# A change to a kernel

A Trainium2 kernel in raw Bass. Each change is traced through the code before it is run; then its result is given, and at the end why.

## The inputs

From the reference program:

~~~python
kernel_name = 'mk_flamingo_gated_d1_seqx_r4_39e51c'
~~~

The reference program's inputs, by name, type and shape:

~~~text
x: float32 [8, 256, 512]
ctx_2048: float32 [8, 256, 512]
g_xattn: float32 [1]
g_ffn: float32 [1]
L0_xattn_ssm_kernel: float32 [32, 512]
L0_xattn_D: float32 [32]
L0_ffn_gate_w: float32 [16, 512]
L0_ffn_w1: float32 [16, 352, 512]
L0_ffn_w2: float32 [16, 512, 352]
L0_ffn_w3: float32 [16, 352, 512]
L0_ffn_sw1: float32 [704, 512]
L0_ffn_sw2: float32 [512, 704]
L0_ffn_sw3: float32 [704, 512]
~~~

## The kernel

This version passes the check below. Parts that the changes do not touch are left out, as marked.

~~~python
from contextlib import ExitStack
from dataclasses import dataclass
import concourse.bass as bass
from concourse import mybir
F32 = mybir.dt.float32
F32R = mybir.dt.float32r
BF16 = mybir.dt.bfloat16
I32 = mybir.dt.int32
U32 = mybir.dt.uint32
ALU = mybir.AluOpType
ACT = mybir.ActivationFunctionType
AX = mybir.AxisListType
P = 128
BATCH, HEADS, HD, L = 8, 32, 8, 512
ROWS = BATCH * HEADS * HD
TILES = ROWS // P
BLOCKS = L // P
PAIRS = HD * (HD + 1) // 2
EXT = HD + HD // 2
GROUPS = 2 * BATCH
PRODROWS = 9
PROD_STEPS = 6
EXPERTS, INTER = 16, 352
SHARED = 2
W13 = BLOCKS * 2 * INTER
ICH = (INTER + P - 1) // P
IPAD = ICH * P
W2 = ICH * L
WROW = W13 + W2
HALF = W13 // 2
SLOT_TILES = (2 * ROWS + EXPERTS * (P - 1)) // P
SLOTS = SLOT_TILES + 1
KV_DVE = 1280
STAGE = SHARED * WROW // TILES
EPS = 1e-5
SKIP = 1 << 20
INFO = 6
FIELDS = 6
LEAD = 11
EVERY = 8
@dataclass(frozen=True)
class Unit:
    n: int
    routed: bool
    i: int
    half: int
    o: int
    @property
    def last(self):
        return self.routed or self.half == SHARED - 1
def phase_two():
    order, rest = [(False, j) for j in range(LEAD)], list(range(LEAD, TILES))
    for s in range(SLOT_TILES):
        order.append((True, s))
        if s % EVERY == EVERY - 1 and rest:
            order.append((False, rest.pop(0)))
    assert not rest
    units = []
    for o, (routed, i) in enumerate(order):
        for half in range(1 if routed else SHARED):
            units.append(Unit(len(units), routed, i, half, o))
    return order, units
ORDER, UNITS = phase_two()
FIRST_R = next(u.n for u in UNITS if u.routed)
N_UNITS = len(UNITS)
ROUTED_AT = {u.i: u.n for u in UNITS if u.routed}
class At:
    def __init__(self, b, a=0, i=None, n=1):
        self.a, self.b, self.i, self.n = (a, b, i, n) if i is not None else (0, b, None, 1)
    def __add__(self, k):
        return At(self.b + k, self.a, self.i, self.n)
    def __sub__(self, k):
        return self + (-k)
    def __mul__(self, k):
        return At(self.b * k, self.a * k, self.i, self.n)
    def half(self):
        assert self.a % 2 == 0
        return At(self.b // 2, self.a // 2, self.i, self.n)
    @property
    def odd(self):
        assert self.a % 2 == 0
        return self.b % 2
    def within(self, low, high):
        ends = {low <= self.b < high, low <= self.b + self.a * (self.n - 1) < high}
        assert len(ends) == 1
        return ends.pop()
    @property
    def v(self):
        return self.b if self.i is None else self.i * self.a + self.b
def wait(eng, sem, count):
    count = count if isinstance(count, At) else At(count)
    if count.i is None and count.b <= 0:
        return
    assert count.b > 0
    eng.wait_ge(sem, count.v)
def view(ap, offset, dims):
    return bass.AP(ap.tensor, ap.offset + offset, [list(ap.ap[0])] + dims)
def program(nc, x, ctx_ext, conv_rows, conv_d, gates, gate_w, weights, out):
    ctx = ExitStack()
    with ctx:
        def sem(name):
            return ctx.enter_context(nc.semaphore(name))
        def sem2(name):
            return [sem(name + "0"), sem(name + "1")]
        def sb(name, shape, dt=F32, stack=ctx):
            return stack.enter_context(nc.sbuf_tensor(name, shape, dt))
        def sb2(name, shape, dt=F32, stack=ctx):
            return [sb(name + "0", shape, dt, stack), sb(name + "1", shape, dt, stack)]
        kpad = [nc.dram_tensor(f"kpad_{n}", (HEADS, 640), F32, kind="Internal").ap() for n in ("hi", "lo")]
        t_rows = nc.dram_tensor("t_rows", (ROWS, L), F32, kind="Internal").ap()
        tT_rows = nc.dram_tensor("tT_rows", (ROWS, L), F32, kind="Internal").ap()
        toeplitz = [bass.AP(k.tensor, 0, [[2 * 640, TILES], [1, P], [640, 2], [1, L]]) for k in kpad]
        x_t = x.rearrange("(t p) l -> t p l", p=P)
        t_t = t_rows.rearrange("(t p) l -> t p l", p=P)
        tT_t = tT_rows.rearrange("(t p) l -> t p l", p=P)
        out_t = out.rearrange("(t p) l -> t p l", p=P)
        ps_conv = [ctx.enter_context(nc.psum_tensor(f"pair{n}", [P, 1024], F32)) for n in range(2)]
        bank = [ps_conv[n // 2][:, n % 2 * 512:n % 2 * 512 + 512] for n in range(4)]
        bank += [ctx.enter_context(nc.psum_tensor(f"bank{n}", [P, 512], F32))[:] for n in range(4, 8)]
        ps_o, ps_q, ps_t, ps_gate = bank[4], bank[5], bank[6], bank[7]
        ps_h, ps_ht, ps_y = [[bank[0], bank[1]], [bank[4], bank[5]]], bank[2], [bank[3], bank[7]]
        ps_rank, ps_total, ps_table = bank[4], bank[5], bank[7]
        ident = sb("ident", [P, P])
        small = sb("small", [P, 8])
        gts = sb("gts", [P, 2])
        hop = sb("hop", [P, 2])
        gw = sb("gw", [P, BLOCKS * EXPERTS])
        shared_hi = sb("shared_hi", [P, SHARED * WROW], F32R)
        shared_lo = sb("shared_lo", [P, SHARED * WROW], F32R)
        logits = sb("logits", [P, TILES * EXPERTS])
        slot_info = sb("slot_info", [P, 3 * SLOTS], I32)
        tile_info = sb("tile_info", [P, INFO * SLOTS], I32)
        own_row = sb("own_row", [P, TILES], I32)
        one = ExitStack()
        cx = sb2("cx", [P, BLOCKS * GROUPS * EXT], F32, one)
        xt = sb2("xt", [P, L], F32, one)
        xn = sb2("xn", [P, L], F32, one)
        stage = sb2("stage", [P, STAGE], F32, one)
        toep_hi, toep_lo = sb2("toep_hi", [P, 2 * L], F32R, one), sb2("toep_lo", [P, 2 * L], F32R, one)
        tT = sb2("tT", [P, L], F32, one)
        t1 = sb2("t1", [P, L], F32, one)
        x2 = sb2("x2", [P, L], F32, one)
        st1, st2 = sb2("st1_", [P, 6], F32, one), sb2("st2_", [P, 6], F32, one)
        mv1, mv2 = sb2("mv1_", [P, 3], F32, one), sb2("mv2_", [P, 3], F32, one)
        sd1, sd2 = sb2("sd1_", [P, 2], F32, one), sb2("sd2_", [P, 2], F32, one)
        kv = sb("kv", [P, BLOCKS * GROUPS * PAIRS], F32, one)
        kv_hi = sb2("kv_hi", [P, BLOCKS * GROUPS * PAIRS], F32R, one)
        kv_lo = sb2("kv_lo", [P, BLOCKS * GROUPS * PAIRS], F32R, one)
        xr = sb2("xr", [P, L], F32, one)
        q = sb2("q", [P, BLOCKS * GROUPS * EXT], F32, one)
        prod = sb2("prod", [P, PRODROWS * P], F32, one)
        krow = sb("krow", [HEADS, 640], F32, one)
        krow_hi, krow_lo = sb("krow_hi", [HEADS, 640], F32R, one), sb("krow_lo", [HEADS, 640], F32R, one)
        drow = sb("drow", [HEADS, 1], F32, one)
        one.close()
        tn = sb2("tn", [P, L])
        tT_hi = sb2("tT_hi", [P, L], F32R)
        tT_lo = sb2("tT_lo", [P, L], F32R)
        hid = sb2("hid", [P, IPAD])
        hT_hi = sb2("hT_hi", [P, IPAD], F32R)
        hT_lo = sb2("hT_lo", [P, IPAD], F32R)
        ys = sb2("ys", [P, L])
        w_hi = [sb("w_hi0", [P, WROW], F32R)]
        w_lo = [sb("w_lo0", [P, WROW], F32R)]
        route = ExitStack()
        io = sb("io", [P, P], F32, route)
        iob = sb("iob", [P, P], BF16, route)
        upper = sb("upper", [P, P], BF16, route)
        ones = sb("ones", [P, P], BF16, route)
        mx = sb("mx", [P, TILES, 8], F32, route)
        mi = sb("mi", [P, TILES, 8], U32, route)
        pick = sb("pick", [P, 2, TILES], F32, route)
        mask = [sb(f"mask{k}", [P, TILES, EXPERTS], F32, route) for k in range(2)]
        both = sb("both", [P, TILES, EXPERTS], BF16, route)
        lex = sb("lex", [P, TILES, EXPERTS + 1], F32, route)
        ssum = sb("ssum", [P, TILES], F32, route)
        wts = sb("wts", [P, 2, TILES], F32, route)
        wres = sb("wres", [P, 2 * TILES], F32, route)
        wpart = sb("wpart", [P, 3, 2 * TILES], BF16, route)
        cum = sb2("cum", [P, TILES, EXPERTS], F32, route)
        cmp = sb("cmp", [P, EXPERTS, TILES], F32, route)
        ntile = sb2("ntile", [P, EXPERTS], F32, route)
        ntile_own = sb("ntile_own", [P, EXPERTS], F32, route)
        slot = sb("slot", [P, 2 * TILES], F32, route)
        sloti = sb("sloti", [P, 3, 2 * TILES], I32, route)
        slotb = sb("slotb", [P, 2, 2 * TILES], BF16, route)
        prow = sb("prow", [P, 2 * TILES], BF16, route)
        trow = sb("trow", [P, 2 * TILES], BF16, route)
        place = sb("place", [P, 2 * TILES, P], BF16, route)
        field = sb("field", [P, 2 * TILES, FIELDS, SLOTS], BF16, route)
        tab = sb("tab", [P, FIELDS, SLOTS], F32, route)
        tcmp = sb("tcmp", [P, SLOTS, EXPERTS], F32, route)
        texp = sb("texp", [P, SLOTS + 1], F32, route)
        tmpf = sb("tmpf", [P, SLOTS], F32, route)
        tnum = sb("tnum", [P, SLOTS], F32, route)
        inum = sb("inum", [P, SLOTS], I32, route)
        route.close()
        w_hi.append(sb("w_hi1", [P, WROW], F32R))
        w_lo.append(sb("w_lo1", [P, WROW], F32R))
        raw = sb("raw", [P, 2 * WROW])
        gates_in = sem("gates_in")
        consts_in, kpad_in, kpad_ok, kpad_out = sem("consts_in"), sem("kpad_in"), sem("kpad_ok"), sem("kpad_out")
        setup_dve, setup_pool, gate_tanh = sem("setup_dve"), sem("setup_pool"), sem("gate_tanh")
        x_in, xr_in, ctx_in, toep_in, stage_in = (sem2(n) for n in ("x_in", "xr_in", "ctx_in", "toep_in", "stage_in"))
        stat1, std1, rstd1, xn_ok = sem("stat1"), sem("std1"), sem("rstd1"), sem("xn_ok")
        q_turned, q_ok, kv_ok = sem("q_turned"), sem("q_ok"), sem("kv_ok")
        kvh_ok, kvl_ok, kvl2_ok = sem("kvh_ok"), sem("kvl_ok"), sem("kvl2_ok")
        krowh_ok, krowl_ok = sem("krowh_ok"), sem("krowl_ok")
        conv_ok, prod_ok, summed = sem("conv_ok"), sem("prod_ok"), sem("summed")
        x2_ok, stat2, std2, rstd2, t_ok = sem("x2_ok"), sem("stat2"), sem("std2"), sem("rstd2"), sem("t_ok")
        t_turned, tT_ok, gate_ok, logits_ok = sem("t_turned"), sem("tT_ok"), sem("gate_ok"), sem("logits_ok")
        shi_ok, slo_ok = sem("shi_ok"), sem("slo_ok")
        x2_out, t_out, tT_out = sem2("x2_out"), sem2("t_out"), sem2("tT_out")
        rt, r_const, r_exp, r_count, r_table = sem("rt"), sem("r_const"), sem("r_exp"), sem("r_count"), sem("r_table")
        r_both, r_tiles, r_places, r_weights = sem("r_both"), sem("r_tiles"), sem("r_places"), sem("r_weights")
        r_fields, r_done = sem("r_fields"), sem("r_done")
        tn_in, row_in = sem2("tn_in"), sem2("row_in")
        tile_turned, tTh_ok, tTl_ok = sem("tile_turned"), sem("tTh_ok"), sem("tTl_ok")
        up_ok, silu_ok, hid_ok = sem("up_ok"), sem("silu_ok"), sem("hid_ok")
        hid_turned, hTh_ok, hTl_ok, down_ok = sem("hid_turned"), sem("hTh_ok"), sem("hTl_ok"), sem("down_ok")
        y_ok = sem("y_ok")
        raw_in = [sem2("rawA_in"), sem2("rawB_in"), sem2("rawC_in")]
        hi_ok = [sem("hiA_ok"), sem("hiB_ok"), sem("hiC_ok")]
        lo_ok = [sem("loA_ok"), sem("loB_ok"), sem("loC_ok")]
        added, hid_zero = sem2("added"), sem("hid_zero")
        PIECE = [(0, HALF), (HALF, W13), (W13, WROW)]
        block = ctx.enter_context(nc.Block())
        def pairs(eng, turn):
            for t in range(3):
                turn(At(t))
            n = (TILES - 4) // 2
            with eng.Fori(0, n) as i:
                for o in (3, 4):
                    turn(At(o, 2, i, n))
            turn(At(TILES - 1))
        FREE_H = 8
        def unit(n):
            return UNITS[n] if 0 <= n < N_UNITS else None
        def fills_at(n):
            u, out = unit(n), []
            if n == 0:
                out.append(2)
            if u and u.last:
                out.append(u.o + 3)
            return [o for o in out if o < len(ORDER)]
        def prepares_at(n):
            u = unit(n)
            out = [1] if n == 0 else [u.o + 2] if u and u.last else []
            return [o for o in out if o < len(ORDER)]
        def split_up_at(n):
            u = unit(n)
            if n == FIRST_R - 1:
                return 0
            return u.i + 1 if u and u.routed and u.i + 1 < SLOT_TILES else None
        def split_down_at(n):
            u = unit(n - 1)
            return u.i if u and u.routed else None
        def done_at(n):
            u = unit(n - 3)
            return u.o if u and u.last else None
        def tn_count(o):
            return 16 * sum(ORDER[k][0] == ORDER[o][0] for k in range(o % 2, o + 1, 2))
        def last_unit(o):
            return max((u.n for u in UNITS if u.o == o), default=-1)
        def half_of(eng, s):
            return eng.value_load(tile_info[0:1, s * INFO + 2:s * INFO + 3], min_val=0, max_val=WROW)
        def wait_raw(eng, n, s):
            eng.wait_ge(raw_in[n][(s - 1) % 2], 16 * ((s + 1) // 2 if s % 2 else s // 2 + 1))
        def form(eng, t):
            p = t.odd
            wait(eng, kvl2_ok, t)
            if t.within(1, 2):
                eng.wait_ge(kvl_ok, 1)
            wait(eng, ctx_in[p], (t.half() + 1) * 16)
            g, hb = BLOCKS * 2, HD * BATCH
            eng.tensor_tensor(view(kv[:], 0, [[PAIRS * BATCH, g], [hb, 4], [1, hb]]),
                              view(cx[p][:], 0, [[EXT * BATCH, g], [0, 4], [1, hb]]),
                              view(cx[p][:], 0, [[EXT * BATCH, g], [BATCH, 4], [1, hb]]),
                              ALU.mult).then_inc(kv_ok, 1)
            eng.tensor_tensor(view(kv[:], 4 * hb, [[PAIRS * BATCH, g], [1, hb // 2]]),
                              view(cx[p][:], 0, [[EXT * BATCH, g], [1, hb // 2]]),
                              view(cx[p][:], hb // 2, [[EXT * BATCH, g], [1, hb // 2]]),
                              ALU.mult).then_inc(kv_ok, 1)
        def h_bank(n):
            return ps_h[1 if n >= FREE_H and n % 2 else 0]
        def y_bank(o):
            return ps_y[0 if o < LEAD else o % 2]
        R_PICK = 2 + 2 * TILES
        R_EXP = R_PICK + 7
        NK = 2 * TILES
        def field_of(n_):
            return view(field[:], n_ * SLOTS, [[FIELDS * SLOTS, NK], [1, SLOTS]])
        @block.sync
        def _(sp):
# ... lines 295 to 304 left out
            sp.wait_ge(kpad_out, 32)
            shared_t = bass.AP(weights.tensor, EXPERTS * P * WROW, [[P * STAGE, TILES], [STAGE, P], [1, STAGE]])
            def load(t, which):
                p = t.odd
                if which == "toep":
                    for part, rows in ((toep_hi, toeplitz[0]), (toep_lo, toeplitz[1])):
                        sp.dma_start(part[p][:].bitcast(F32).rearrange("p (h c) -> p h c", h=2),
                                     rows[bass.ds(t.v, 1)].rearrange("x p h c -> (x p) h c")).then_inc(toep_in[p], 16)
                if which == "ctx":
                    sp.dma_start(cx[p][:], ctx_ext[bass.ds(t.v, 1)].rearrange("x p c -> (x p) c")).then_inc(ctx_in[p], 16)
                if which == "x":
                    sp.dma_start(xt[p][:], x_t[bass.ds(t.v, 1)].rearrange("x p c -> (x p) c")).then_inc(x_in[p], 16)
                if which == "xr":
                    sp.dma_start(xr[p][:], x_t[bass.ds(t.v, 1)].rearrange("x p c -> (x p) c")).then_inc(xr_in[p], 16)
                if which == "stage":
                    sp.dma_start(stage[p][:],
                                 shared_t[bass.ds(t.v, 1)].rearrange("x p c -> (x p) c")).then_inc(stage_in[p], 16)
            load(At(0), "toep")
            load(At(1), "ctx")
# ... lines 324 to 329 left out
            def store(t, which):
                p = t.odd
                to, src, ready, done = {"x2": (out_t, x2, x2_ok, x2_out), "t": (t_t, t1, t_ok, t_out),
                                        "tT": (tT_t, tT, tT_ok, tT_out)}[which]
                wait(sp, ready, t + 1)
                sp.dma_start(to[bass.ds(t.v, 1)].rearrange("x p c -> (x p) c"), src[p][:]).then_inc(done[p], 16)
            def turn(t):
                first, ahead = t.within(0, 1), not t.within(TILES - 2, TILES)
                if ahead:
                    wait(sp, kv_ok, (t + 1) * 2)
# ... lines 340 to 342 left out
                if not first:
                    store(t - 1, "x2")
                    if not t.within(TILES - 1, TILES):
                        load(t + 1, "xr")
                if ahead:
# ... lines 348 to 352 left out
                if ahead:
                    wait(sp, conv_ok, (t + 1) * 8)
                    load(t + 2, "toep")
            turn(At(0))
# ... lines 357 to 362 left out
            def load_rows(o):
                routed, j = ORDER[o]
                if not routed:
                    wait(sp, tTl_ok, o - 1)
                    sp.dma_start(tn[o % 2][:], tT_t[j]).then_inc(tn_in[o % 2], 16)
# ... lines 368 to 379 left out
            def info(s, field, most):
                return sp.value_load(tile_info[0:1, s * INFO + field:s * INFO + field + 1], min_val=0, max_val=most)
            LAST_ROW = (EXPERTS - 1) * P
            def load_next(s, pieces):
                row, new, half = info(s, 3, LAST_ROW), info(s, 4, 1), info(s, 5, WROW)
                for n_ in pieces:
                    a, b = PIECE[n_]
                    wait_raw(sp, n_, s)
                    wait(sp, lo_ok[n_], s)
                    sp.dma_start(raw[:, bass.ds(half + a, b - a)], weights[bass.ds(row, P), a:b],
                                 cond=(new > 0)).then_inc(raw_in[n_][s % 2], 16)
            for n in range(N_UNITS + 3):
# ... lines 392 to 394 left out
                if n == 16:
                    sp.wait_ge(r_done, 1)
                    row = info(0, 0, LAST_ROW)
                    for n_ in range(3):
                        a, b = PIECE[n_]
                        sp.dma_start(raw[:, a:b], weights[bass.ds(row, P), a:b]).then_inc(raw_in[n_][1], 16)
                    load_next(0, (0, 1, 2))
                if u and u.routed and u.i + 1 < SLOT_TILES - 1:
# ... lines 403 to 409 left out
        def _(act):
# ... lines 411 to 414 left out
            def std_x(t):
                wait(act, stat1, (t + 1) * 2)
                act.activation(sd1[t.odd][:, 0:1], mv1[t.odd][:, 1:2], ACT.Sqrt, bias=small[:, 0:1]).then_inc(std1, 1)
            def std_x2(t):
                wait(act, stat2, (t + 1) * 2)
                act.activation(sd2[t.odd][:, 0:1], mv2[t.odd][:, 1:2], ACT.Sqrt, bias=small[:, 0:1]).then_inc(std2, 1)
            def norm_x(t):
                p = t.odd
                wait(act, q_turned, t - 1)
                wait(act, rstd1, (t + 1) * 2)
                act.activation(xn[p][:], xt[p][:], ACT.Identity, bias=mv1[p][:, 2:3],
                               scale=sd1[p][:, 1:2]).then_inc(xn_ok, 1)
            def norm_x2(t):
                p = t.odd
                wait(act, t_out[p], t.half() * 16)
                wait(act, t_turned, t - 1)
                wait(act, rstd2, (t + 1) * 2)
                act.activation(t1[p][:], x2[p][:], ACT.Identity, bias=mv2[p][:, 2:3],
                               scale=sd2[p][:, 1:2]).then_inc(t_ok, 1)
            def q_copy(t):
                p = t.odd
                wait(act, prod_ok, (t - 1) * 4 * PROD_STEPS)
                wait(act, q_turned, t + 1)
                src = ps_q[:].rearrange("p (l c) -> p l c", l=BLOCKS)
                dst = q[p][:].rearrange("p (l c) -> p l c", l=BLOCKS)
                act.activation(dst[:, :, 0:P], src, ACT.Copy).then_inc(q_ok, 1)
                act.activation(dst[:, :, P:], src[:, :, 0:GROUPS * EXT - P], ACT.Copy).then_inc(q_ok, 1)
            def tT_copy(t):
                wait(act, t_turned, t + 1)
                wait(act, tT_out[t.odd], t.half() * 16)
                wait(act, gate_ok, t - 1)
                act.activation(tT[t.odd][:], ps_t[:], ACT.Copy).then_inc(tT_ok, 1)
            def split_kv_hi(t):
                p = t.odd
                wait(act, conv_ok, (t - 1) * 8)
                wait(act, kv_ok, (t + 1) * 2)
                act.activation(kv_hi[p][:], kv[:], ACT.Copy).then_inc(kvh_ok, 1)
            def split_shared(t):
                p = t.odd
                wait(act, stage_in[p], (t.half() + 1) * 16)
                act.activation(shared_hi[:, bass.ds(t.v * STAGE, STAGE)], stage[p][:], ACT.Copy).then_inc(shi_ok, 1)
            act.wait_ge(kpad_ok, 1)
            act.activation(krow_hi[:], krow[:], ACT.Copy).then_inc(krowh_ok, 1)
# ... lines 458 to 476 left out
            def tile_hi(o):
                routed, i = ORDER[o]
                if routed:
                    act.wait_ge(tile_turned, i + 1)
                    src = ps_t
                else:
                    act.wait_ge(tn_in[o % 2], tn_count(o))
                    wait(act, up_ok, last_unit(o - 2) + 1)
                    src = tn[o % 2]
                act.activation(tT_hi[o % 2][:], src[:], ACT.Copy).then_inc(tTh_ok, 1)
# ... lines 487 to 490 left out
            def weigh_out(o):
                routed, i = ORDER[o]
                act.wait_ge(down_ok, last_unit(o) + 1)
                wait(act, added[o % 2], o // 2 * 16)
                by = slot_info[:, 3 * i + 2:3 * i + 3].bitcast(F32) if routed else small[:, 2:3]
                act.activation(ys[o % 2][:], y_bank(o)[:], ACT.Copy, scale=by).then_inc(y_ok, 1)
            for n in range(N_UNITS + 3):
# ... lines 498 to 508 left out
                if (s := split_down_at(n)) is not None:
                    half = half_of(act, s)
                    wait_raw(act, 2, s)
                    if s >= 2:
                        act.wait_ge(down_ok, ROUTED_AT[s - 2] + 1)
                    act.activation(w_hi[s % 2][:, W13:WROW], raw[:, bass.ds(half + W13, W2)],
                                   ACT.Copy).then_inc(hi_ok[2], 1)
                if unit(n):
# ... lines 517 to 534 left out
        def _(dve):
# ... lines 536 to 538 left out
            dve.wait_ge(kpad_in, 32)
            dve.tensor_tensor(krow[:, P - 1:P], krow[:, P - 1:P], drow[:], ALU.add).then_inc(kpad_ok, 1)
            dve.wait_ge(krowh_ok, 1)
            dve.tensor_tensor(krow_lo[:], krow[:], krow_hi[:].bitcast(F32), ALU.subtract).then_inc(krowl_ok, 1)
            def stats(src, st, mv, ok, t):
                p = t.odd
                dve.bn_stats(st[p][:], src[p][:]).then_inc(ok, 1)
                wait(dve, ok, t * 2 + 1)
                dve.tensor_copy(hop[:, 1:2], hop[:, 0:1])
                dve.bn_aggr(mv[p][:, 0:2], st[p][:]).then_inc(ok, 1)
            def stats_x(t):
                wait(dve, x_in[t.odd], (t.half() + 1) * 16)
                stats(xt, st1, mv1, stat1, t)
            def scale_x(t):
                p = t.odd
                wait(dve, std1, t + 1)
                dve.reciprocal(sd1[p][:, 1:2], sd1[p][:, 0:1]).then_inc(rstd1, 1)
                wait(dve, rstd1, t * 2 + 1)
                dve.tensor_scalar(mv1[p][:, 2:3], mv1[p][:, 0:1], sd1[p][:, 1:2], -1.0,
                                  ALU.mult, ALU.mult).then_inc(rstd1, 1)
            def residual(t):
                p = t.odd
                wait(dve, x2_out[p], t.half() * 16)
                wait(dve, xr_in[p], (t.half() + 1) * 16)
                wait(dve, summed, (t + 1) * 4)
                dve.scalar_tensor_tensor(x2[p][:], ps_o[:], small[:, 1:2], xr[p][:],
                                         ALU.mult, ALU.add).then_inc(x2_ok, 1)
                wait(dve, x2_ok, t + 1)
                stats(x2, st2, mv2, stat2, t)
            def scale_x2(t):
                p = t.odd
                wait(dve, std2, t + 1)
                dve.reciprocal(sd2[p][:, 1:2], sd2[p][:, 0:1]).then_inc(rstd2, 1)
                wait(dve, rstd2, t * 2 + 1)
                dve.tensor_scalar(mv2[p][:, 2:3], mv2[p][:, 0:1], sd2[p][:, 1:2], -1.0,
                                  ALU.mult, ALU.mult).then_inc(rstd2, 1)
            def products(t, lb):
                par = lb % 2
                G, HB = GROUPS, HD * BATCH
                for h in range(2):
                    y = ps_conv[par][:, h * 512:h * 512 + 512]
                    qo = lb * GROUPS * EXT + h * BATCH
                    po = h * BATCH
                    qq, pp = q[t.odd][:], prod[par][:]
                    if h == 0:
                        wait(dve, summed, t * 4 + lb - 1)
                        if lb == 0:
                            wait(dve, q_ok, (t + 1) * 2)
                    wait(dve, conv_ok, t * 8 + 2 * lb + h + 1)
                    dve.tensor_tensor(view(pp, po, [[P + G, 4], [G, HD], [1, BATCH]]),
                                      view(y, 0, [[HB, 4], [BATCH, HD], [1, BATCH]]),
                                      view(qq, qo, [[0, 4], [G, HD], [1, BATCH]]), ALU.mult).then_inc(prod_ok, 1)
                    dve.tensor_tensor(view(pp, po + 5 * P, [[P, 3], [G, HD], [1, BATCH]]),
                                      view(y, HB, [[HB, 3], [BATCH, HD], [1, BATCH]]),
                                      view(qq, qo + G, [[G, 3], [G, HD], [1, BATCH]]), ALU.mult).then_inc(prod_ok, 1)
                    dve.tensor_tensor(view(pp, po + 8 * P, [[4 * G, 2], [G, 4], [1, BATCH]]),
                                      view(y, 4 * HB, [[0, 2], [BATCH, 4], [1, BATCH]]),
                                      view(qq, qo + 4 * G, [[4 * G, 2], [G, 4], [1, BATCH]]), ALU.mult).then_inc(prod_ok, 1)
            def split_first_kv():
                dve.wait_ge(kvh_ok, 1)
                dve.tensor_tensor(kv_lo[0][:, 0:KV_DVE], kv[:, 0:KV_DVE], kv_hi[0][:, 0:KV_DVE].bitcast(F32),
                                  ALU.subtract).then_inc(kvl_ok, 1)
            def logits_copy(t):
                wait(dve, gate_ok, t + 1)
                dve.tensor_scalar(logits[:, bass.ds(t.v * EXPERTS, EXPERTS)], ps_gate[:, 0:EXPERTS], 1.0, None,
                                  ALU.mult).then_inc(logits_ok, 1)
            form(dve, At(0))
            stats_x(At(0))
            dve.memset(prod[0][:], 0.0).then_inc(setup_dve, 1)
            scale_x(At(0))
            dve.memset(prod[1][:], 0.0).then_inc(setup_dve, 1)
            split_first_kv()
            dve.wait_ge(gate_tanh, 1)
            dve.wait_ge(setup_dve, 5)
            def turn(t):
                first, last = t.within(0, 1), t.within(TILES - 1, TILES)
                products(t, 0)
                if not first:
                    residual(t - 1)
                if not first and not t.within(1, 2):
                    logits_copy(t - 2)
                products(t, 1)
                if not first:
                    scale_x2(t - 1)
                if not last:
                    stats_x(t + 1)
                products(t, 2)
                if not last:
                    scale_x(t + 1)
                products(t, 3)
            pairs(dve, turn)
            def tile_lo(o):
                dve.wait_ge(tTh_ok, o + 1)
                src = ps_t if ORDER[o][0] else tn[o % 2]
                dve.tensor_tensor(tT_lo[o % 2][:], src[:], tT_hi[o % 2][:].bitcast(F32),
                                  ALU.subtract).then_inc(tTl_ok, 1)
# ... lines 635 to 638 left out
            dve.wait_ge(slo_ok, TILES)
            dve.wait_ge(conv_ok, 8 * TILES)
            dve.memset(hid[0][:, INTER:IPAD], 0.0).then_inc(hid_zero, 1)
            dve.memset(hid[1][:, INTER:IPAD], 0.0).then_inc(hid_zero, 1)
            dve.wait_ge(hid_zero, 2)
            count = [0]
            def did(ins):
                count[0] += 1
                ins.then_inc(rt, 1)
            def chain():
                dve.wait_ge(rt, count[0])
            E_, T_ = EXPERTS, TILES
            def pick_experts(tiles):
                for t in tiles:
                    did(dve.max(mx[:, t, :], logits[:, t * E_:(t + 1) * E_]))
                chain()
                for t in tiles:
                    did(dve.max_index(mi[:, t, :], mx[:, t, :], logits[:, t * E_:(t + 1) * E_]))
            def masks():
                chain()
# ... lines 659 to 662 left out
                for k in range(2):
                    did(dve.tensor_tensor(mask[k][:], view(io[:], 0, [[0, T_], [1, E_]]),
                                          view(pick[:, k, :], 0, [[1, T_], [0, E_]]), ALU.is_equal))
                did(dve.tensor_tensor(lex[:, :, 0:E_], logits[:].rearrange("p (t e) -> p t e", e=E_),
                                      view(mx[:], 0, [[8, T_], [0, E_]]), ALU.subtract))
                did(dve.tensor_tensor(lex[:, :, E_:E_ + 1], mx[:, :, 1:2], mx[:, :, 0:1], ALU.subtract))
                chain()
                did(dve.tensor_tensor(both[:], mask[0][:], mask[1][:], ALU.add))
                assert count[0] == R_EXP
                dve.wait_ge(rt, count[0])
                dve.tensor_copy(hop[:, 1:2], hop[:, 0:1]).then_inc(r_both, 1)
            def softmax_weights():
                dve.wait_ge(r_exp, 1)
                did(dve.tensor_reduce(ssum[:], lex[:, :, 0:E_], AX.X, ALU.add))
                chain()
                did(dve.reciprocal(ssum[:], ssum[:]))
# ... lines 679 to 693 left out
            def rows_of_experts():
                dve.wait_ge(r_count, 1)
                chain()
                did(dve.tensor_copy(cum[0][:], ps_total[:, 0:T_ * E_].rearrange("p (t e) -> p t e", e=E_)))
                for n_ in range(4):
                    d, src, dst = 1 << n_, cum[n_ % 2], cum[1 - n_ % 2]
                    chain()
                    did(dve.tensor_copy(dst[:, 0:d, :], src[:, 0:d, :]))
                    did(dve.tensor_tensor(dst[:, d:, :], src[:, d:, :], src[:, 0:T_ - d, :], ALU.add))
# ... lines 703 to 741 left out
            def tiles_of_choices():
                chain()
                dve.tensor_tensor(field_of(2), view(iob[:], 0, [[0, NK], [1, SLOTS]]),
                                  view(slotb[:, 0, :], 0, [[1, NK], [0, SLOTS]]), ALU.is_equal).then_inc(r_tiles, 1)
            def places(part):
                n, n0 = NK // 4, part * NK // 4
                dve.tensor_tensor(place[:, n0:n0 + n, :], view(iob[:], 0, [[0, n], [1, P]]),
                                  view(slotb[:, 1, :], n0, [[1, n], [0, P]]), ALU.is_equal).then_inc(r_places, 1)
# ... lines 750 to 778 left out
            def experts_behind():
                chain()
                did(dve.tensor_scalar(ntile[0][:], ntile_own[:], -64.0, 64.0, ALU.mult, ALU.add))
                did(dve.tensor_scalar(tnum[:], io[:, 0:SLOTS], float(P), None, ALU.mult))
                chain()
                did(dve.tensor_tensor(ntile[0][:], ntile[0][:], io[:, 0:E_], ALU.add))
                did(dve.tensor_tensor(tcmp[:], view(ntile[1][:], 0, [[0, SLOTS], [1, E_]]),
                                      view(tnum[:], 0, [[1, SLOTS], [0, E_]]), ALU.is_le))
                chain()
                did(dve.tensor_scalar(tcmp[:], tcmp[:], 64.0, None, ALU.mult))
            def next_experts():
                chain()
                did(dve.tensor_tensor(tcmp[:], tcmp[:], view(ntile[0][:], 0, [[0, SLOTS], [1, E_]]), ALU.add))
                chain()
                did(dve.tensor_reduce(tnum[:], tcmp[:], AX.X, ALU.min))
                chain()
                did(dve.tensor_scalar(texp[:, 1:], tnum[:], float(E_), None, ALU.is_lt))
                did(dve.tensor_scalar(ti[:, :, 3], tnum[:], float(E_ - 1), float(P), ALU.min, ALU.mult))
                chain()
                did(dve.tensor_tensor(ti[:, :, 4], texp[:, 1:], tmpf[:], ALU.mult))
# ... lines 799 to 816 left out
            def route(u):
                if u == 1:
                    logits_copy(At(TILES - 1))
                    dve.wait_ge(logits_ok, TILES)
                    dve.wait_ge(r_const, 1)
                    dve.memset(texp[:, 0:1], -1.0).then_inc(rt, 1)
# ... lines 823 to 853 left out
            for n in range(N_UNITS + 3):
                if (s := split_up_at(n)) is not None:
                    half = half_of(dve, s)
                    for n_ in (0, 1):
                        a, b = PIECE[n_]
                        dve.wait_ge(hi_ok[n_], s + 1)
                        dve.tensor_tensor(w_lo[s % 2][:, a:b], raw[:, bass.ds(half + a, b - a)],
                                          w_hi[s % 2][:, a:b].bitcast(F32), ALU.subtract).then_inc(lo_ok[n_], 1)
                if (s := split_down_at(n)) is not None:
                    half = half_of(dve, s)
                    dve.wait_ge(hi_ok[2], s + 1)
                    dve.tensor_tensor(w_lo[s % 2][:, W13:WROW], raw[:, bass.ds(half + W13, W2)],
                                      w_hi[s % 2][:, W13:WROW].bitcast(F32), ALU.subtract).then_inc(lo_ok[2], 1)
                if unit(n):
                    dve.wait_ge(silu_ok, n + 1)
                    dve.tensor_tensor(hid[n % 2][:, 0:INTER], hid[n % 2][:, 0:INTER], h_bank(n)[1][:, 0:INTER],
                                      ALU.mult).then_inc(hid_ok, 1)
                if unit(n - 1):
                    m = n - 1
                    dve.wait_ge(hTh_ok, m + 1)
                    dve.tensor_tensor(hT_lo[m % 2][:], ps_ht[:, 0:IPAD], hT_hi[m % 2][:].bitcast(F32),
                                      ALU.subtract).then_inc(hTl_ok, 1)
                for o in prepares_at(n):
                    tile_lo(o)
                route(n)
        @block.tensor
        def _(pe):
            pe.wait_ge(setup_pool, 2)
            def turn_rows(src, dst, ok):
                for c in range(BLOCKS):
                    last = pe.transpose(dst[:, c * P:(c + 1) * P], src[:, c * P:(c + 1) * P], ident[:])
                last.then_inc(ok, 1)
            def turn_q(t):
                wait(pe, q_ok, t * 2)
                wait(pe, xn_ok, t + 1)
                turn_rows(xn[t.odd], ps_q, q_turned)
            def turn_t(t):
                wait(pe, tT_ok, t)
                wait(pe, t_ok, t + 1)
                turn_rows(t1[t.odd], ps_t, t_turned)
            def gate(t):
                if t.within(0, 1):
                    pe.wait_ge(consts_in, 16)
                wait(pe, logits_ok, t)
                wait(pe, tT_ok, t + 1)
                for c in range(BLOCKS):
                    last = pe.matmul(ps_gate[:, 0:EXPERTS], tT[t.odd][:, c * P:(c + 1) * P],
                                     gw[:, c * EXPERTS:(c + 1) * EXPERTS], start=(c == 0), stop=(c == BLOCKS - 1))
                last.then_inc(gate_ok, 1)
            def conv(t, lb):
                p = t.odd
                n = BATCH * PAIRS
                for h in range(2):
                    if h == 0:
                        if lb == 0:
                            wait(pe, toep_in[p], (t.half() + 1) * 32)
                            if t.within(0, 1):
                                pe.wait_ge(kvl_ok, 1)
                            wait(pe, kvl2_ok, t + 1)
                        wait(pe, prod_ok, (t * 4 + lb - 1) * PROD_STEPS)
                    for mb in range(lb + 1):
                        d = lb - mb
                        o = (mb * 2 + h) * n
                        k = h * L + d * P
                        for m, (w, z) in enumerate(((toep_hi, kv_hi), (toep_hi, kv_lo), (toep_lo, kv_hi))):
                            mm = pe.matmul(ps_conv[lb % 2][:, h * 512:h * 512 + n], w[p][:, k:k + P], z[p][:, o:o + n],
                                           start=(mb == 0 and m == 0), stop=(mb == lb and m == 2))
                    mm.then_inc(conv_ok, 1)
            def sum_rows(t, lb):
                if lb == 0:
                    wait(pe, x2_ok, t)
                wait(pe, prod_ok, (t * 4 + lb + 1) * PROD_STEPS)
                for r in range(PRODROWS):
                    mm = pe.matmul(ps_o[:, lb * P:(lb + 1) * P], prod[lb % 2][:, r * P:(r + 1) * P], ident[:],
                                   is_transpose=True, start=(r == 0), stop=(r == PRODROWS - 1))
                mm.then_inc(summed, 1)
            turn_q(At(0))
            def turn(t):
                first, last = t.within(0, 1), t.within(TILES - 1, TILES)
                conv(t, 0)
                if not first and not t.within(1, 2):
                    gate(t - 2)
                if not first:
                    sum_rows(t - 1, 3)
                conv(t, 1)
                sum_rows(t, 0)
                conv(t, 2)
                sum_rows(t, 1)
                conv(t, 3)
                if not first:
                    turn_t(t - 1)
                if not last:
                    turn_q(t + 1)
                sum_rows(t, 2)
            pairs(pe, turn)
            gate(At(TILES - 2))
            sum_rows(At(TILES - 1), 3)
            def turn_tile(o):
                pe.wait_ge(row_in[o % 2], tn_count(o))
                wait(pe, tTl_ok, o)
                turn_rows(tn[o % 2], ps_t, tile_turned)
            def parts(hi, lo, whi, wlo):
                return (hi, whi), (hi, wlo), (lo, whi)
            def up(u):
                n = u.n
                wait(pe, hid_ok, n if n <= FREE_H else n - 1)
                if u.routed:
                    whi, wlo, f0 = w_hi[u.i % 2], w_lo[u.i % 2], 0
                    pe.wait_ge(lo_ok[0], u.i + 1)
                    pe.wait_ge(lo_ok[1], u.i + 1)
                else:
                    whi, wlo, f0 = shared_hi, shared_lo, u.half * WROW
                    pe.wait_ge(slo_ok, TILES)
                pe.wait_ge(tTl_ok, u.o + 1)
                for c in range(BLOCKS):
                    for k, (a, w) in enumerate(parts(tT_hi[u.o % 2], tT_lo[u.o % 2], whi, wlo)):
                        for n_, dst in enumerate(h_bank(n)):
                            f = f0 + (c * 2 + n_) * INTER
                            mm = pe.matmul(dst[:, 0:INTER], a[:, c * P:(c + 1) * P], w[:, f:f + INTER],
                                           start=(c == 0 and k == 0), stop=(c == BLOCKS - 1 and k == 2))
                mm.then_inc(up_ok, 1)
            def turn_hidden(n):
                wait(pe, hTl_ok, n)
                pe.wait_ge(hid_ok, n + 1)
                for c in range(ICH):
                    last = pe.transpose(ps_ht[:, c * P:(c + 1) * P], hid[n % 2][:, c * P:(c + 1) * P], ident[:])
                last.then_inc(hid_turned, 1)
            def down(u):
                n = u.n
                if u.routed:
                    whi, wlo, f0 = w_hi[u.i % 2], w_lo[u.i % 2], W13
                    pe.wait_ge(lo_ok[2], u.i + 1)
                else:
                    whi, wlo, f0 = shared_hi, shared_lo, u.half * WROW + W13
                if u.routed or u.half == 0:
                    wait(pe, y_ok, u.o if u.o <= LEAD else u.o - 1)
                first, last = u.routed or u.half == 0, u.last
                pe.wait_ge(hTl_ok, n + 1)
                for c in range(ICH):
                    for k, (a, w) in enumerate(parts(hT_hi[n % 2], hT_lo[n % 2], whi, wlo)):
                        mm = pe.matmul(y_bank(u.o)[:], a[:, c * P:(c + 1) * P], w[:, f0 + c * L:f0 + (c + 1) * L],
                                       start=(first and c == 0 and k == 0), stop=(last and c == ICH - 1 and k == 2))
                mm.then_inc(down_ok, 1)
            for n in range(N_UNITS + 3):
                if unit(n):
# ... lines 999 to 1010 left out
                if n == 3:
# ... lines 1012 to 1015 left out
                    pe.matmul(ps_rank[:, 0:TILES * EXPERTS], upper[:], flat, start=True, stop=True)
                    pe.matmul(ps_total[:, 0:TILES * EXPERTS], ones[:], flat, start=True, stop=True).then_inc(r_count, 1)
                if n == 14:
                    pe.wait_ge(r_fields, FIELDS - 1)
                    pe.wait_ge(r_places, 4)
                    for k in range(2 * TILES):
                        mm = pe.matmul(ps_table[:, 0:FIELDS * SLOTS], place[:, k, :],
                                       field[:, k, :, :].rearrange("p f s -> p (f s)"),
                                       start=(k == 0), stop=(k == 2 * TILES - 1))
                    mm.then_inc(r_table, 1)
        @block.gpsimd
        def _(pool):
            pool.iota(slot_info[:, 0:P].bitcast(F32), [[1, P]], base=0, channel_multiplier=-1,
                      allow_small_or_imprecise_dtypes=True).then_inc(setup_pool, 1)
            pool.wait_ge(setup_pool, 1)
            pool.tensor_scalar(ident[:], slot_info[:, 0:P].bitcast(F32), 0.0, None, ALU.is_equal).then_inc(setup_pool, 1)
            def split_shared(t):
                p = t.odd
                o = t * STAGE
                wait(pool, shi_ok, t + 1)
                pool.tensor_tensor(shared_lo[:, bass.ds(o.v, STAGE)], stage[p][:],
                                   shared_hi[:, bass.ds(o.v, STAGE)].bitcast(F32), ALU.subtract).then_inc(slo_ok, 1)
            def split_kv(t):
                wait(pool, kvh_ok, t + 1)
                a = KV_DVE if t.within(0, 1) else 0
                pool.tensor_tensor(kv_lo[t.odd][:, a:], kv[:, a:], kv_hi[t.odd][:, a:].bitcast(F32),
                                   ALU.subtract).then_inc(kvl2_ok, 1)
            split_kv(At(0))
            def turn(t):
                if not t.within(TILES - 1, TILES):
                    form(pool, t + 1)
                split_shared(t)
                if not t.within(TILES - 1, TILES):
                    split_kv(t + 1)
            pairs(pool, turn)
            pool.wait_ge(conv_ok, 8 * TILES)
            pool.wait_ge(summed, 4 * TILES)
            pool.wait_ge(gate_ok, TILES)
            pool.wait_ge(t_ok, TILES)
# ... lines 1055 to 1071 left out
            def gather(o):
                routed, i = ORDER[o]
                if not routed:
                    return
                if i == 0:
                    pool.wait_ge(r_done, 1)
                wait(pool, tTl_ok, o - 1)
                pool.indirect_dma_start(out=tn[o % 2][:], out_offset=None, in_=t_rows,
                                        in_offset=bass.IndirectOffsetOnAxis(ap=slot_info[:, 3 * i:3 * i + 1], axis=0),
                                        bounds_check=ROWS - 1, oob_is_err=False).then_inc(row_in[o % 2], 16)
            def add_out(o):
                routed, i = ORDER[o]
                rows = slot_info[:, 3 * i + 1:3 * i + 2] if routed else own_row[:, i:i + 1]
                pool.wait_ge(y_ok, o + 1)
                if o > 0:
                    pool.wait_ge(added[(o - 1) % 2], ((o - 1) // 2 + 1) * 16)
                pool.indirect_dma_start(out=out, out_offset=bass.IndirectOffsetOnAxis(ap=rows, axis=0),
                                        in_=ys[o % 2][:], in_offset=None, bounds_check=ROWS - 1, oob_is_err=False,
                                        compute_op=ALU.add).then_inc(added[o % 2], 16)
            for n in range(N_UNITS + 3):
                for o in fills_at(n):
# ... lines 1093 to 1101 left out
def kernel(**inputs):
# ... lines 1103 to 1105 left out
    def a(name):
        return np.asarray(inputs[name])
# ... lines 1108 to 1111 left out
    def up(w1, w3):
        w = np.stack([w1, w3], 1).reshape(-1, 2, INTER, BLOCKS, P)
        return w.transpose(0, 4, 3, 1, 2).reshape(-1, P, W13)
    def down(w2):
        w = np.zeros((w2.shape[0], IPAD, L), w2.dtype)
        w[:, :INTER] = w2.transpose(0, 2, 1)
        return w.reshape(-1, ICH, P, L).transpose(0, 2, 1, 3).reshape(-1, P, W2)
# ... lines 1119 to 1135 left out
    aps = [nc.dram_tensor(k, v.shape, mybir.dt.from_np(v.dtype), kind="ExternalInput").ap() for k, v in arrays.items()]
    aps.append(nc.dram_tensor("out_0", (ROWS, L), F32, kind="ExternalOutput").ap())
# ... lines 1138 to 1141 left out
~~~

## The check

Each version is built for the chip and then run in the instruction-level simulator with its race detector on. The run must end, and the outputs must be finite and agree with the reference within bounds. A version can fail by a data race, a semaphore race, a deadlock, NaN or inf, wrong values, a read of memory that it has not written, or a refusal by the build. The simulator fills memory that was never written with NaN and refuses most reads of bytes that still belong to an earlier tile.

## Change 1, to the kernel above

~~~diff
--- before.py
+++ after.py
@@ -18,7 +18,7 @@
 PAIRS = HD * (HD + 1) // 2
 EXT = HD + HD // 2
 GROUPS = 2 * BATCH
-PRODROWS = 9
+PRODROWS = 5
 PROD_STEPS = 6
 EXPERTS, INTER = 16, 352
 SHARED = 2
@@ -117,8 +117,9 @@
         ps_conv = [ctx.enter_context(nc.psum_tensor(f"pair{n}", [P, 1024], F32)) for n in range(2)]
         bank = [ps_conv[n // 2][:, n % 2 * 512:n % 2 * 512 + 512] for n in range(4)]
         bank += [ctx.enter_context(nc.psum_tensor(f"bank{n}", [P, 512], F32))[:] for n in range(4, 8)]
-        ps_o, ps_q, ps_t, ps_gate = bank[4], bank[5], bank[6], bank[7]
+        ps_o, ps_q, ps_t, ps_rows = bank[4], bank[5], bank[6], bank[7]
         ps_h, ps_ht, ps_y = [[bank[0], bank[1]], [bank[4], bank[5]]], bank[2], [bank[3], bank[7]]
+        gate_early, gate_late = ps_conv[1][:, 512 + L - EXPERTS:512 + L], bank[7][:, 0:EXPERTS]
         ps_rank, ps_total, ps_table = bank[4], bank[5], bank[7]
         ident = sb("ident", [P, P])
         small = sb("small", [P, 8])
@@ -149,6 +150,7 @@
         xr = sb2("xr", [P, L], F32, one)
         q = sb2("q", [P, BLOCKS * GROUPS * EXT], F32, one)
         prod = sb2("prod", [P, PRODROWS * P], F32, one)
+        rows = sb2("rows", [P, L], F32, one)
         krow = sb("krow", [HEADS, 640], F32, one)
         krow_hi, krow_lo = sb("krow_hi", [HEADS, 640], F32R, one), sb("krow_lo", [HEADS, 640], F32R, one)
         drow = sb("drow", [HEADS, 1], F32, one)
@@ -206,7 +208,7 @@
         q_turned, q_ok, kv_ok = sem("q_turned"), sem("q_ok"), sem("kv_ok")
         kvh_ok, kvl_ok, kvl2_ok = sem("kvh_ok"), sem("kvl_ok"), sem("kvl2_ok")
         krowh_ok, krowl_ok = sem("krowh_ok"), sem("krowl_ok")
-        conv_ok, prod_ok, summed = sem("conv_ok"), sem("prod_ok"), sem("summed")
+        conv_ok, prod_ok, rows_ok, summed = sem("conv_ok"), sem("prod_ok"), sem("rows_ok"), sem("summed")
         x2_ok, stat2, std2, rstd2, t_ok = sem("x2_ok"), sem("stat2"), sem("std2"), sem("rstd2"), sem("t_ok")
         t_turned, tT_ok, gate_ok, logits_ok = sem("t_turned"), sem("tT_ok"), sem("gate_ok"), sem("logits_ok")
         shi_ok, slo_ok = sem("shi_ok"), sem("slo_ok")
@@ -266,6 +268,8 @@
             return eng.value_load(tile_info[0:1, s * INFO + 2:s * INFO + 3], min_val=0, max_val=WROW)
         def wait_raw(eng, n, s):
             eng.wait_ge(raw_in[n][(s - 1) % 2], 16 * ((s + 1) // 2 if s % 2 else s // 2 + 1))
+        def ps_gate(t):
+            return gate_late if t.within(TILES - 1, TILES) else gate_early
         def form(eng, t):
             p = t.odd
             wait(eng, kvl2_ok, t)
@@ -588,19 +592,23 @@
                     dve.tensor_tensor(view(pp, po, [[P + G, 4], [G, HD], [1, BATCH]]),
                                       view(y, 0, [[HB, 4], [BATCH, HD], [1, BATCH]]),
                                       view(qq, qo, [[0, 4], [G, HD], [1, BATCH]]), ALU.mult).then_inc(prod_ok, 1)
-                    dve.tensor_tensor(view(pp, po + 5 * P, [[P, 3], [G, HD], [1, BATCH]]),
+                    if h == 0:
+                        wait(dve, rows_ok, t * 4 + lb)
+                    dve.tensor_tensor(view(ps_rows, po, [[P, 3], [G, HD], [1, BATCH]]),
                                       view(y, HB, [[HB, 3], [BATCH, HD], [1, BATCH]]),
                                       view(qq, qo + G, [[G, 3], [G, HD], [1, BATCH]]), ALU.mult).then_inc(prod_ok, 1)
-                    dve.tensor_tensor(view(pp, po + 8 * P, [[4 * G, 2], [G, 4], [1, BATCH]]),
+                    dve.tensor_tensor(view(ps_rows, po + 3 * P, [[4 * G, 2], [G, 4], [1, BATCH]]),
                                       view(y, 4 * HB, [[0, 2], [BATCH, 4], [1, BATCH]]),
                                       view(qq, qo + 4 * G, [[4 * G, 2], [G, 4], [1, BATCH]]), ALU.mult).then_inc(prod_ok, 1)
+                wait(dve, prod_ok, (t * 4 + lb + 1) * PROD_STEPS)
+                dve.tensor_tensor(rows[par][:], ps_rows, prod[par][:, 0:L], ALU.add).then_inc(rows_ok, 1)
             def split_first_kv():
                 dve.wait_ge(kvh_ok, 1)
                 dve.tensor_tensor(kv_lo[0][:, 0:KV_DVE], kv[:, 0:KV_DVE], kv_hi[0][:, 0:KV_DVE].bitcast(F32),
                                   ALU.subtract).then_inc(kvl_ok, 1)
             def logits_copy(t):
                 wait(dve, gate_ok, t + 1)
-                dve.tensor_scalar(logits[:, bass.ds(t.v * EXPERTS, EXPERTS)], ps_gate[:, 0:EXPERTS], 1.0, None,
+                dve.tensor_scalar(logits[:, bass.ds(t.v * EXPERTS, EXPERTS)], ps_gate(t), 1.0, None,
                                   ALU.mult).then_inc(logits_ok, 1)
             form(dve, At(0))
             stats_x(At(0))
@@ -897,7 +905,7 @@
                 wait(pe, logits_ok, t)
                 wait(pe, tT_ok, t + 1)
                 for c in range(BLOCKS):
-                    last = pe.matmul(ps_gate[:, 0:EXPERTS], tT[t.odd][:, c * P:(c + 1) * P],
+                    last = pe.matmul(ps_gate(t), tT[t.odd][:, c * P:(c + 1) * P],
                                      gw[:, c * EXPERTS:(c + 1) * EXPERTS], start=(c == 0), stop=(c == BLOCKS - 1))
                 last.then_inc(gate_ok, 1)
             def conv(t, lb):
@@ -922,9 +930,10 @@
             def sum_rows(t, lb):
                 if lb == 0:
                     wait(pe, x2_ok, t)
-                wait(pe, prod_ok, (t * 4 + lb + 1) * PROD_STEPS)
+                wait(pe, rows_ok, t * 4 + lb + 1)
                 for r in range(PRODROWS):
-                    mm = pe.matmul(ps_o[:, lb * P:(lb + 1) * P], prod[lb % 2][:, r * P:(r + 1) * P], ident[:],
+                    part = (rows if r < BLOCKS else prod)[lb % 2]
+                    mm = pe.matmul(ps_o[:, lb * P:(lb + 1) * P], part[:, r * P:(r + 1) * P], ident[:],
                                    is_transpose=True, start=(r == 0), stop=(r == PRODROWS - 1))
                 mm.then_inc(summed, 1)
             turn_q(At(0))
~~~

### Trace

1. Hunks in order.
- `PRODROWS` goes 9→5, so `prod` shrinks.
- Bank 7 becomes `ps_rows`. `gate_early` is bank 3, columns 496..511; `gate_late` is bank 7, columns 0..15.
- `rows`, two [P,512] F32 buffers, is added.
- Semaphore `rows_ok` is added.
- `ps_gate(t)` picks late for t=15 and early otherwise.
- `products` sends two of its three multiplies to bank 7, waits on `rows_ok` and `prod_ok`, then adds into `rows[par]`.
- `logits_copy` and `gate` use `ps_gate(t)`.
- `sum_rows` waits on `rows_ok` and reads four `rows` parts and one `prod` part.

2. Space: `prod` loses 2·4·512 = 4096 bytes per partition and `rows` adds 2·2048 = 4096. The net change is zero.

3. Does the new product layout keep the sum? The first multiply has step P+G = 144, four groups of 128, so it covers 0..559 inside the 640 columns. The old rows 5..7 land at bank 7 columns 0..383, and the old row 8 at 384..511 through `[[4 * G, 2], [G, 4], [1, BATCH]]`. With h=0 and h=1 all 512 columns are written before the add. Four old rows fold onto `prod[par][:, 0:L]`, and row 4 stays at 512..639. Five transposes then sum the same nine rows. The gaps in `prod` are zero from the memsets, ordered by `dve.wait_ge(setup_dve, 5)`.

4. Are the operands legal? The multiplies read `y` from PSUM and `q` from SBUF and write fp32 to PSUM. The add reads `ps_rows` from PSUM and `prod` from SBUF. Each has one PSUM tensor input, which the Trainium skill (PSUM) allows; it also requires 4-byte writes, and F32 meets that.

5. Is the add ordered on Vector? `wait(dve, prod_ok, (t * 4 + lb + 1) * PROD_STEPS)` asks for 6 at t=0, lb=0, for 150 at t=6, lb=0 and for 384 at t=15, lb=3. Six increments per block reach exactly these. The next bank 7 write waits for `rows_ok` at t*4+lb: 0, then 1, and 63 for the last block. That closes the overwrite hazard, including for the later read of `prod`.

6. Can `rows[par]` be overwritten while TensorE reads it? Before block k the first multiply waits for `summed` ≥ k−1, which is block k−2 with the same parity, and the add follows it. `sum_rows` waits for `rows_ok` ≥ k+1, and that add itself followed all six product completions. Both `rows` and `prod` row 4 are covered. No cycle appears: conv still depends on `prod_ok`, not on a later sum.

7. Do the gate columns overlap conv bytes? Conv width n is 8·36 = 288. Odd blocks write bank 3 columns 0..287, while the gate uses 496..511. The bytes are disjoint. The gate group completes before conv(t,1) starts, so accumulation bits do not mix two open groups, and a conv start clears bits but leaves the logits data.

8. Is bank access also ordered? The Trainium skill (PSUM) states that two engines on one bank and quadrant collide even at disjoint columns. Bank 3 therefore needs order between gate, conv, `products` and `logits_copy`. Take t=2. TensorE runs conv(2,0), gate(0), sum_rows(1,3), conv(2,1). Gate(0) waits for `logits_ok` 0, skipped, and `tT_ok` ≥ 1. Conv(2,0) before it waited for `prod_ok` ≥ (8−1)·6 = 42, so blocks 0..6 are finished. Block 7, products(1,3), is still free to run; its h=1 multiplies read bank 3 as `ps_conv[1][:, 512:1024]`. The wait for `rows_ok` ≥ 8 sits in sum_rows(1,3), after the gate. Nothing orders gate(0)'s writes with those reads.

9. Could `tT_ok` supply that order? It reaches 1 through turn_t(0) and `tT_copy(0)`, which depend on `t_ok` ≥ 1, hence residual(0) and scale_x2(0) on Vector in turn 1. Those precede products(1,3), so they do not prove it finished. At t=8, gate(6) waits for `logits_ok` ≥ 6 and `tT_ok` ≥ 7. The former comes from logits_copy(5) in Vector turn 7, before products(7,1). The gap repeats in the middle trips.

10. The other direction: logits_copy(0) in Vector turn 2 waits only for `gate_ok` ≥ 1 and reads bank 3. TensorE proceeds after sum_rows(1,3) to conv(2,1), whose wait is `prod_ok` ≥ 8·6 = 48, already met by block 7. Conv(2,1) h=1 starts a group in bank 3. No wait there names `logits_ok`; the nearest one is in gate(1), a turn later. Vector still has products(2,0) and residual(1) before the copy, so an overlap of copy and conv writes is open at every t≥2.

11. Last trips: `gate(At(TILES - 2))` follows the loop, with waits `logits_ok` ≥ 14 and `tT_ok` ≥ 15. Products(15,3) can still read bank 3, and the wait for `rows_ok` ≥ 64 is in the following sum_rows. It is the same gap. The `gate_late` call site lies in omitted lines. Its copy in `route` runs after all products on Vector. The omitted parts of the ACT `turn` do not add waits to the TensorE or Vector lines printed in full here.

12. Weighing: the arithmetic, space, `rows_ok` counts and SBUF hazards close. The shared use of bank 3 does not: the gate write against the products(t−1,3) reads, and the logits read against the conv(t,1) writes, are unordered from t=2 on. Values would stay right if only bytes mattered, but the check counts bank conflicts as races. The forecast is a data race in PSUM bank 3, between TensorE and Vector.

Verdict before the run: it fails with a data race (chance of passing: 8 in 100).

### Result

The version failed with a data race.

~~~text
PsumBankConflict: PSUM bank conflict (core 0): PE WRITE(pair1) and the earlier DVE READ(pair1) both use PSUM bank 3, partitions 0-31, and nothing orders them: the earlier instruction is DVE instruction #86 and engine PE is only synchronized with DVE instructions through #80.
Prior Instruction I-8715 : DVE TensorTensor out=[dt.float32@bank7_set+392:[[512, 128], [16, 8], [1, 8]]] in=[dt.float32@pair1_set+768:[[1024, 128], [0, 2], [1, 32]], dt.float32@q1_set+648:[[768, 128], [16, 8], [1, 8]]] op=AluOpType.mult  update:S[prod_ok]++1
Current Instruction I-11862 :  PE Matmult wait:S[tT_ok]>=1 out=[dt.float32@pair1_set+1008:[[1024, 128], [1, 16]]] in=[dt.float32@gw_set:[[64, 128], [1, 16]], dt.float32@tT0_set:[[512, 128], [1, 128]]] start_tensor_calc=True stop_tensor_calc=False tile_size=(128, 128) tile_position=(0, 0) 
~~~

## Trying a fix

Step 8 found this. The PE write at `pair1` offset 1008, waiting `tT_ok`>=1, is gate(0); PE is ordered only through DVE #80, while read #86 belongs to products(1,3). Steps 10 and 11 name the matching gaps at the logits copy and in the tail.

~~~diff
--- before.py
+++ after.py
@@ -941,8 +941,9 @@
                 first, last = t.within(0, 1), t.within(TILES - 1, TILES)
                 conv(t, 0)
+                if not first:
+                    sum_rows(t - 1, 3)
                 if not first and not t.within(1, 2):
                     gate(t - 2)
-                if not first:
-                    sum_rows(t - 1, 3)
+                    wait(pe, logits_ok, t - 1)
                 conv(t, 1)
                 sum_rows(t, 0)
@@ -956,6 +957,6 @@
                 sum_rows(t, 2)
             pairs(pe, turn)
+            sum_rows(At(TILES - 1), 3)
             gate(At(TILES - 2))
-            sum_rows(At(TILES - 1), 3)
             def turn_tile(o):
                 pe.wait_ge(row_in[o % 2], tn_count(o))
~~~

`sum_rows(t - 1, 3)` waits for `rows_ok` >= 4t, past every read of products(t-1,3), before the gate writes bank 3. `logits_ok` >= t-1 then holds conv(t,1) until logits_copy(t-2) has read. The new wait could deadlock, but products(t,0), residual(t-1) and that copy need only work TensorE has already issued. The left-out Scalar turn and the tail copy are the remaining risk, likely unchanged in order. Chance of passing: 87 in 100.

The patched version passed the check.

The run confirms that the gate write and the reads of `products(t-1, 3)` are now ordered; it did not test the new `logits_ok` wait or the tail swap alone, and the patched version was not run on a chip. This is a cure; from t=2 on it gives up the overlap of conv(t,1) with `products(t, 0)`, `residual(t - 1)` and the logits copy, since the copy follows both on Vector. The forecast's "need only work TensorE has already issued" is false: `residual` also waits for the transfers behind `x2_out` and `xr_in`. The tail copy was a guess at left-out lines.

## Why change 1 failed

The rule is the PSUM page's in the Trainium skill: different engines must be ordered per bank and quadrant, even at disjoint columns. The check enforces it.

In the original, the gate had bank 7 to itself during the first phase, with `gate_ok` and `logits_ok` between its two users.

On a chip, an overlap in time raises `PSUM_COLLISION` and the reader mostly gets wrong data. How often these two would overlap was not run.

The trace in hindsight. Step 8 decided it. One slip: step 4 says "The multiplies read `y` from PSUM and `q` from SBUF and write fp32 to PSUM". Two of the three per half do; the first writes `prod` in SBUF.

Steps 9 and 11 argued that the `tT_ok` path, through the partly left-out ACT `turn`, gives no order; "only synchronized with DVE instructions through #80" settles that for the first trip.

Step 10's second fault, `logits_copy(0)` against `conv(2,1)` h=1, follows from the printed waits, but no run showed it. The patched version keeps the logits in bank 3 and closes it with the wait for `logits_ok` ≥ t−1. Step 11's tail case was not shown by a run either; the patched version closes it by running `sum_rows(At(TILES - 1), 3)` before the gate.

To carry over. When a small PSUM result moves into spare columns of a bank that other engines use, check that the new access is ordered against every other engine's accesses to that bank and quadrant, those before it and those after it, since disjoint columns do not keep them from colliding.
